# Re-pipelining of the attend phase: prefetch distances, per-buffer load semaphores and per-engine step order

A Trainium2 kernel in raw Bass, reviewed for correctness before it was run.

## The reference

~~~python
import numpy as np
import jax
import jax.numpy as jnp
def _softmax(x, axis=-1):
    return jax.nn.softmax(x, axis=axis)
def _gelu(x):
    return jax.nn.gelu(x, approximate=True)
def _silu(x):
    return jax.nn.silu(x)
def _sigmoid(x):
    return jax.nn.sigmoid(x)
def _layernorm(x, axis=-1, eps=1e-05):
    m = jnp.mean(x, axis=axis, keepdims=True)
    v = jnp.var(x, axis=axis, keepdims=True)
    return (x - m) / jnp.sqrt(v + eps)
def _scatter_add(tgt, idx, src, axis=0):
    return tgt.at[idx].add(src)
def _segment_sum(src, seg, n):
    return jax.ops.segment_sum(src, seg, n)
kernel_name = 'mk_gnn_preln_d1_gnn_r32_5a95ae'
def setup_inputs(seed: int=0):
    np.random.seed(seed)
    _w = jnp.asarray
    def _rec_inputs():
        import jax
        import jax.numpy as jnp
        _gk = jax.random.key(seed)
        x = -0.000202 + 1 * jax.random.normal(jax.random.fold_in(_gk, 1), (50000, 128), jnp.float32)
        src = jax.random.randint(jax.random.fold_in(_gk, 2), (50000,), 0, 50000, jnp.int32)
        dst = jax.random.randint(jax.random.fold_in(_gk, 3), (50000,), 0, 50000, jnp.int32)
        _o = jnp.argsort(dst, stable=True)
        src = src[_o]
        dst = dst[_o]
        return (x, src, dst)
    x, src, dst = _rec_inputs()
    def _L0_gnn_setup():
        import jax, jax.numpy as jnp
        import numpy as np
        N_NODES = 50000
        N_EDGES = 25000
        LATDIM = 128
        HEAD = 4
        key = jax.random.key(seed)
        k1, k2, k3, k4, k5, k6 = jax.random.split(key, 6)
        scale = 1.0 / np.sqrt(LATDIM)
        return {'embeds': jax.random.normal(k1, (N_NODES, LATDIM), dtype=jnp.float32), 'qW': jax.random.normal(k2, (LATDIM, LATDIM), dtype=jnp.float32) * scale, 'kW': jax.random.normal(k3, (LATDIM, LATDIM), dtype=jnp.float32) * scale, 'vW': jax.random.normal(k4, (LATDIM, LATDIM), dtype=jnp.float32) * scale, 'rows': jax.random.randint(k5, (N_EDGES,), 0, N_NODES, dtype=jnp.int32), 'cols': jax.random.randint(k6, (N_EDGES,), 0, N_NODES, dtype=jnp.int32)}
    _L0_gnn_all = _L0_gnn_setup()
    _L0_gnn_in = {k: v for k, v in _L0_gnn_all.items() if k in ('qW', 'kW', 'vW')}
    del _L0_gnn_all
    return {'x': x, 'src': src, 'dst': dst, 'L0_gnn_qW': _L0_gnn_in['qW'], 'L0_gnn_kW': _L0_gnn_in['kW'], 'L0_gnn_vW': _L0_gnn_in['vW']}
def reference(x, src, dst, L0_gnn_qW, L0_gnn_kW, L0_gnn_vW):
    import jax
    import jax.numpy as jnp
    def _L0_gnn_ref(embeds, qW, kW, vW, rows, cols):
        import jax, jax.numpy as jnp
        import numpy as np
        N_NODES = 50000
        N_EDGES = 25000
        LATDIM = 128
        HEAD = 4
        n_nodes, latdim = embeds.shape
        head_dim = latdim // HEAD
        rowEmb = embeds[rows]
        colEmb = embeds[cols]
        q = (rowEmb @ qW).reshape(-1, HEAD, head_dim)
        k = (colEmb @ kW).reshape(-1, HEAD, head_dim)
        v = (colEmb @ vW).reshape(-1, HEAD, head_dim)
        att = jnp.einsum('ehd,ehd->eh', q, k)
        att = jnp.clip(att, -10.0, 10.0)
        expAtt = jnp.exp(att)
        attNorm = jax.ops.segment_sum(expAtt, rows, num_segments=n_nodes)[rows]
        att = expAtt / (attNorm + 1e-08)
        res = (att[:, :, None] * v).reshape(-1, latdim)
        out = jax.ops.segment_sum(res, rows, num_segments=n_nodes)
        return out
    h = jnp.maximum(_layernorm(x, axis=-1), 0.0)
    x = x + _L0_gnn_ref(h, L0_gnn_qW, L0_gnn_kW, L0_gnn_vW, src, dst)
    return x
_drawn_inputs = setup_inputs
def setup_inputs(seed=0):
    import zlib
    import numpy as np
    out = dict(_drawn_inputs(seed))
    spreads = {}
    factors = {}
    for name, (base, spread) in spreads.items():
        noise = np.random.default_rng([zlib.crc32(name.encode()), seed]).standard_normal(out[name].shape)
        drawn = base * np.exp(spread * noise) if base else spread * noise
        out[name] = jnp.asarray(drawn.astype(out[name].dtype))
    for name, factor in factors.items():
        out[name] = (out[name] * factor).astype(out[name].dtype)
    return out
~~~

## The kernel before

This version passed the check below.

Parts that the change does not touch are left out, as marked.

~~~python
from contextlib import ExitStack
import concourse.bass as bass
from concourse import mybir
F32 = mybir.dt.float32
BF16 = mybir.dt.bfloat16
I32 = mybir.dt.int32
ALU = mybir.AluOpType
ACT = mybir.ActivationFunctionType
AX_X = mybir.AxisListType.X
LN_EPS = 1e-5
NORM_EPS = 1e-8
CLIP = 10.0
HEADS = 4
LANES = 125
EG = 8
BUCKET = 98
SLOTS = 128
def gnn_kernel(nc, x, src, dst, qW, kW, vW, out):
    N, D = x.shape
    E = src.shape[0]
    T = E // LANES
    HD = D // HEADS
    W = D + HEADS
    ROWS = N // LANES
    RB = 4
    FAR = 65536
    NB = 512
    NP = NB // 2
    DEEP = 4
    NHOT = 4
    FIELDS = 3
    COLS = -(-NB // FIELDS)
    GB = 3
    FAR_SLOT = float(1 << 20)
    NG = T // EG
    GN = 128 * EG
    ND = N // GN
    LAST = (N - ND * GN) // EG
    TAIL = N - (NP - 1) * 2 * BUCKET
    assert N <= NB * BUCKET and 0 < TAIL <= BUCKET and T % EG == 0 and (N - ND * GN) % EG == 0
    assert 2 * SLOTS <= 256 and FIELDS * 8 <= 24 and ND == NG - 2 and ND % GB == 0 and NP % DEEP == 0
    h_dram = nc.dram_tensor("h_rows", [N, D], F32, kind="Internal").ap()
    q_dram = nc.dram_tensor("q_rows", [NB * BUCKET, D], F32, kind="Internal").ap()
    slots = nc.dram_tensor("slots", [2 * NB * SLOTS, 1], I32, kind="Internal").ap()
    slot_rows = slots.rearrange("(c b s) o -> b c (s o)", b=128, s=SLOTS)
    acc = nc.dram_tensor("acc", [N, W], F32, kind="Internal").ap()
# ... lines 47 to 51 left out
    with ExitStack() as ctx:
        def sb(name, shape, dt=F32):
            return ctx.enter_context(nc.sbuf_tensor(name, shape, dt))
        def psum(name, shape):
            return ctx.enter_context(nc.psum_tensor(name, shape, F32))
        def sem(name):
            return ctx.enter_context(nc.semaphore(name))
        ident = sb("ident", [128, 128])
        before = sb("before", [128, 128])
        q_w = sb("q_w", [128, D])
        kv_w = sb("kv_w", [128, 2 * D])
        eps_col = sb("eps_col", [128, 1])
        src_i = sb("src_i", [LANES, T], I32)
# ... lines 65 to 73 left out
        iota_b = sb("iota_b", [LANES, COLS], BF16)
        iota_f = sb("iota_f", [128, BUCKET])
        upto = sb("upto", [LANES, 2, LANES], BF16)
        col_f = sb("col_f", [LANES, T])
# ... lines 78 to 121 left out
        a_h = sb("a_h", [SLOTS, DEEP, 2, D])
        a_q = sb("a_q", [BUCKET, DEEP, 2, D])
        a_x = sb("a_x", [BUCKET, DEEP, 2, D])
        a_hot = sb("a_hot", [SLOTS, DEEP, 2, BUCKET])
        a_T = sb("a_T", [128, 2, 4, 128])
        a_qe = sb("a_qe", [SLOTS, 2, 2, D])
        a_prod = sb("a_prod", [SLOTS, 2, 2, D])
        a_att = sb("a_att", [SLOTS, 2, 2, HEADS])
        a_clip = sb("a_clip", [SLOTS, 2, 2, HEADS])
        a_res = sb("a_res", [SLOTS, 2, 2, W])
        a_den = sb("a_den", [BUCKET, 2, 2, HEADS])
        a_inv = sb("a_inv", [BUCKET, 2, 2, HEADS])
        a_mean = sb("a_mean", [BUCKET, 2, 2, D])
        a_out = sb("a_out", [BUCKET, DEEP, 2, D])
        g_zero = sb("g_zero", [LANES, 20 * W])
        g_idx = sb("g_idx", [LANES, 2], I32)
# ... lines 138 to 158 left out
        p_count, p_hT, p_q = bank[0:2], bank[2:4], bank[4:6]
        p_kv, p_aT, p_qe, p_sum = bank[0:2], bank[2:4], bank[4:6], bank[6:8]
        s_in = sem("s_in")
        s_passed = sem("s_passed")
# ... lines 163 to 183 left out
        sn_stats = sem("sn_stats")
        sn_mv = sem("sn_mv")
        sn_ln = sem("sn_ln")
        sn_rstd = sem("sn_rstd")
        sn_bias = sem("sn_bias")
        sn_h = sem("sn_h")
        sn_hT = sem("sn_hT")
        sn_hTc = sem("sn_hTc")
        sn_q = sem("sn_q")
        sn_qc = sem("sn_qc")
        s_over = sem("s_over")
        s_osum = sem("s_osum")
        s_left = sem("s_left")
        s_slots = sem("s_slots")
        s_slotf = sem("s_slotf")
        s_slotT = sem("s_slotT")
        s_dec = sem("s_dec")
        s_dst = sem("s_dst")
        sa_idx = sem("sa_idx")
        sa_hot = sem("sa_hot")
        sa_T = sem("sa_T")
        sa_Tc = sem("sa_Tc")
        sa_kv = sem("sa_kv")
        sa_qe = sem("sa_qe")
        sa_qc = sem("sa_qc")
        sa_prod = sem("sa_prod")
        sa_att = sem("sa_att")
        sa_clip = sem("sa_clip")
        sa_exp = sem("sa_exp")
        sa_res = sem("sa_res")
        sa_sum = sem("sa_sum")
        sa_den = sem("sa_den")
        sa_inv = sem("sa_inv")
        sa_mean = sem("sa_mean")
        sa_out = sem("sa_out")
        se_put = [sem(f"se_put{b}") for b in range(GB)]
        sn_x = [sem(f"sn_x{b}") for b in range(GB)]
        sn_hout = [sem(f"sn_hout{b}") for b in range(GB)]
        sn_qout = [sem(f"sn_qout{b}") for b in range(GB)]
        sa_h = [sem(f"sa_h{b}") for b in range(DEEP)]
        sa_n = [sem(f"sa_n{b}") for b in range(DEEP)]
        sa_store = [sem(f"sa_store{b}") for b in range(DEEP)]
        sg_zero = sem("sg_zero")
        sg_cleared = sem("sg_cleared")
        sg_idx = sem("sg_idx")
        sg_gathered = sem("sg_gathered")
        sg_scattered = sem("sg_scattered")
        sg_stats = sem("sg_stats")
        sg_mv = sem("sg_mv")
        sg_ln = sem("sg_ln")
        sg_rstd = sem("sg_rstd")
        sg_norm = sem("sg_norm")
        sg_xT = sem("sg_xT")
        sg_hT = sem("sg_hT")
        sg_qkv = sem("sg_qkv")
        sg_q = sem("sg_q")
        sg_sb = sem("sg_sb")
        sg_sT = sem("sg_sT")
        sg_sel = sem("sg_sel")
        sg_cnt = sem("sg_cnt")
        sg_far = sem("sg_far")
        sg_to = sem("sg_to")
        sg_prod = sem("sg_prod")
        sg_att = sem("sg_att")
        sg_clip = sem("sg_clip")
        sg_exp = sem("sg_exp")
        sg_res = sem("sg_res")
        sg_agg = sem("sg_agg")
        sg_new = sem("sg_new")
        sf_done = sem("sf_done")
        sf_in = sem("sf_in")
        sf_r = sem("sf_r")
        sf_o = sem("sf_o")
        sf_out = sem("sf_out")
        block = ctx.enter_context(nc.Block())
        def hold(eng, semaphore, value):
            eng.wait_ge(semaphore, value)
            eng.sem_inc(s_passed, 1)
        def general_sync(sp):
            sp.wait_ge(sg_zero, 1)
            with sp.Fori(0, T // 20) as i:
# ... lines 265 to 292 left out
        def general_vector(dve):
# ... lines 294 to 330 left out
            with dve.Fori(0, ROWS // RB) as i:
# ... lines 332 to 336 left out
                for t in range(RB):
                    last = dve.tensor_tensor(f_o[:, t, :].rearrange("p (h d) -> p h d", h=HEADS),
                                             f_acc[:, t, 0:D].rearrange("p (h d) -> p h d", h=HEADS),
                                             f_r[:, t, :].unsqueeze(2).to_broadcast([LANES, HEADS, HD]), ALU.mult)
                last.then_inc(sf_o, 1)
                dve.wait_ge(sf_o, 2 * i + 1)
                dve.tensor_tensor(f_o[:], f_o[:], f_x[:], ALU.add).then_inc(sf_o, 1)
        def general_scalar(act):
            with act.Fori(0, T) as i:
                act.wait_ge(sg_mv, 2 * i + 2)
                act.activation(g_rstd[:, 0, :], g_mv[:, :, 1], ACT.Ln, bias=eps_col[0:LANES, :]).then_inc(sg_ln, 1)
                act.wait_ge(sg_ln, i + 1)
                act.activation(g_rstd[:, 1, :], g_rstd[:, 0, :], ACT.Exp, scale=-0.5).then_inc(sg_rstd, 1)
                act.wait_ge(sg_xT, i + 1)
                act.activation(g_hT[:], p_T[:, 0:2 * LANES].rearrange("p (k l) -> p k l", k=2),
# ... lines 352 to 354 left out
                act.wait_ge(sg_clip, i + 1)
                act.activation(g_res[:, D:W], g_att[:, 1, :], ACT.Exp).then_inc(sg_exp, 1)
        def general_tensor(pe):
            with pe.Fori(0, T) as i:
# ... lines 359 to 361 left out
                for k in range(2):
                    last = pe.transpose(p_T[:, k * LANES:(k + 1) * LANES], g_x[:, k, :], ident[0:LANES, 0:LANES])
                last.then_inc(sg_xT, 1)
                pe.wait_ge(sg_hT, i + 1)
                pe.matmul(p_qkv[0:LANES, 0:D], g_hT[:, 0, :], q_w[:], start=True, stop=True)
                pe.matmul(p_qkv[0:LANES, D:3 * D], g_hT[:, 1, :], kv_w[:], start=True, stop=True).then_inc(sg_qkv, 1)
                pe.wait_ge(sg_res, i + 1)
                pe.wait_ge(sg_sel, i + 1)
                pe.matmul(p_agg[0:LANES, 0:W], g_sel[:], g_res[:], start=True, stop=True).then_inc(sg_agg, 1)
        def need(eng, semaphore, value):
            if not isinstance(value, int) or value > 0:
                eng.wait_ge(semaphore, value)
        def steps(eng, step, first, lo, hi, last, period):
            for k in range(first, lo):
                step(k // period, k % period)
            with eng.Fori(lo // period, hi // period) as m:
                for b in range(period):
                    step(m, b)
            for k in range(hi, last):
                step(k // period, k % period)
        def later(m, b, by, period):
            q, r = divmod(b + by, period)
            return m + q, r, period * (m + q) + r
        def there(k, count):
            return not isinstance(k, int) or 0 <= k < count
        def node_rows(dram, g, parts):
            return dram[bass.ds(g * GN, parts * EG)].rearrange("(p r) d -> p r d", r=EG)
        def parts_of(g):
            return LAST if isinstance(g, int) and g == ND else 128
        def groups(eng, step, first=0, last=NG):
            steps(eng, step, first, GB, ND - GB, last, GB)
        def sort_sync(sp):
            def load(m, b, g):
                if there(g, ND + 1):
                    need(sp, sn_h, EG * (g - GB + 1))
                    parts = parts_of(g)
                    sp.dma_start(n_x[0:parts, b], node_rows(x, g, parts)).then_inc(sn_x[b], 16)
            def step(m, b):
                load(*later(m, b, 1, GB))
                m, b, g = later(m, b, -1, GB)
                if there(g, ND + 1):
                    parts = parts_of(g)
                    sp.wait_ge(sn_h, EG * g + EG)
                    sp.dma_start(node_rows(h_dram, g, parts), n_h[0:parts, b]).then_inc(sn_hout[b], 16)
                m, b, g = later(m, b, -1, GB)
                if there(g, ND + 1):
                    parts = parts_of(g)
                    sp.wait_ge(sn_qc, 2 * g + 2)
                    sp.dma_start(node_rows(q_dram, g, parts), n_q[0:parts, b]).then_inc(sn_qout[b], 16)
            load(0, 0, 0)
            groups(sp, step, last=NG + 1)
        def sort_pool(pool):
            pool.wait_ge(s_cleared, 16)
            def step(m, b):
                g = GB * m + b
                hold(pool, se_pay, g + 1)
                hold(pool, se_slot, g + 1)
                for j in range(EG):
                    pool.indirect_dma_start(slots, bass.IndirectOffsetOnAxis(ap=e_slot[:, b, j:j + 1], axis=0),
                                            e_pay[:, b, j:j + 1], None,
                                            bounds_check=2 * NB * SLOTS - 1, oob_is_err=False).then_inc(se_put[b], 16)
            groups(pool, step)
        def sort_vector(dve):
            def hot(t, j):
                need(dve, se_free, t - NHOT + 1)
                dve.tensor_scalar(e_hot[:, j % NHOT, :], iota_b[:], col_f[:, bass.ds(t, 1)], unit_f[:, bass.ds(t, 1)],
                                  ALU.is_equal, ALU.mult).then_inc(se_hot, 1)
            def slot_of(m, b, g, part):
# ... lines 430 to 448 left out
                if part == 6:
                    need(dve, se_put[b], 16 * EG * m)
                    dve.wait_ge(se_over, g + 1)
                    dve.wait_ge(se_in, g + 1)
                    dve.tensor_tensor(e_slot[:, b, :], e_in[:, b, :], over_f[:, at], ALU.add).then_inc(se_slot, 1)
            def step(m, b):
                g = GB * m + b
                m_p, b_p, g_p = later(m, b, -1, GB)
                for j in range(EG):
                    t = EG * g + j
                    if there(t + 1, T):
                        hot(t + 1, j + 1)
                    if there(g, ND + 1):
                        parts = parts_of(g)
                        if j == 0:
                            dve.wait_ge(sn_x[b], 16 * m + 16)
                        dve.bn_stats(n_stats[0:parts, b, j, :], n_x[0:parts, b, j, :]).then_inc(sn_stats, 1)
                    if there(g_p, ND + 1):
                        parts = parts_of(g_p)
                        if j == 1:
# ... lines 469 to 471 left out
                        if j == 4:
                            dve.wait_ge(sn_rstd, g_p + 1)
                            dve.scalar_tensor_tensor(n_bias[0:parts, b_p, :], n_mv[0:parts, b_p, :, 0], -1.0,
                                                     n_rstd[0:parts, b_p, :], ALU.mult, ALU.mult).then_inc(sn_bias, 1)
                    if there(g_p, NG):
                        slot_of(m_p, b_p, g_p, j)
                    if there(t, T):
                        need(dve, se_seen, t)
                        dve.wait_ge(se_counted, t + 1)
                        dve.tensor_tensor_reduce(e_skip[:], p_count[j % 2][0:LANES, 0:COLS], e_hot[:, j % NHOT, :], 1.0,
                                                 0.0, ALU.mult, ALU.add, e_raw[:, b, j:j + 1]).then_inc(se_seen, 1)
            hot(0, 0)
            groups(dve, step, last=NG + 1)
        def sort_scalar(act):
            def step(m, b):
                g = GB * m + b
                if there(g, NG):
                    need(act, se_put[b], 16 * EG * m)
                    act.activation(e_pay[:, b, :], pay_f[:, bass.ds(EG * g, EG)], ACT.Copy).then_inc(se_pay, 1)
                m1, b1, g1 = later(m, b, -1, GB)
                m2, b2, g2 = later(m, b, -2, GB)
                if there(g1, ND + 1):
                    parts = parts_of(g1)
                    act.wait_ge(sn_mv, EG * g1 + EG)
                    act.activation(n_ln[0:parts, b1, :], n_mv[0:parts, b1, :, 1], ACT.Ln,
                                   bias=eps_col[0:parts, :]).then_inc(sn_ln, 1)
                    act.wait_ge(sn_ln, g1 + 1)
                    act.activation(n_rstd[0:parts, b1, :], n_ln[0:parts, b1, :], ACT.Exp,
                                   scale=-0.5).then_inc(sn_rstd, 1)
                if there(g2, ND + 1):
                    parts = parts_of(g2)
                    for s in range(2):
                        need(act, sn_q, 2 * g2 + s - 1)
                        act.wait_ge(sn_hT, 2 * g2 + s + 1)
                        act.activation(n_hT[:, s, 0:4 * parts], p_hT[s][:, 0:4 * parts], ACT.Copy).then_inc(sn_hTc, 1)
                if there(g1, ND + 1):
                    parts = parts_of(g1)
                    need(act, sn_hout[b1], 16 * m1)
                    act.wait_ge(sn_bias, g1 + 1)
                    for j in range(EG):
                        act.activation(n_h[0:parts, b1, j, :], n_x[0:parts, b1, j, :], ACT.Relu,
                                       bias=n_bias[0:parts, b1, j:j + 1],
                                       scale=n_rstd[0:parts, b1, j:j + 1]).then_inc(sn_h, 1)
                if there(g2, ND + 1):
                    parts = parts_of(g2)
                    need(act, sn_qout[b2], 16 * m2)
                    for s in range(2):
                        act.wait_ge(sn_q, 2 * g2 + s + 1)
                        act.activation(n_q[0:parts, b2, 4 * s:4 * s + 4, :],
                                       p_q[s][0:parts, :].rearrange("p (r d) -> p r d", d=D),
                                       ACT.Copy).then_inc(sn_qc, 1)
            groups(act, step, last=NG + 1)
        def sort_tensor(pe):
            def count(t, j, part, wait_for, to_signal):
                pe.wait_ge(*wait_for)
                pe.matmul(p_count[j % 2][0:LANES, 0:COLS], upto[:, part, :], e_hot[:, j % NHOT, :], start=False,
                          stop=True, skip_group_check=True).then_inc(to_signal, 1)
            def step(m, b):
                g = GB * m + b
                m2, b2, g2 = later(m, b, -2, GB)
                dense = there(g2, ND + 1)
                parts = parts_of(g2)
                for j in range(EG):
                    t = EG * g + j
                    if there(t + 1, T):
                        count(t + 1, j + 1, 0, (se_hot, t + 2), se_counted)
                    if dense and j in (1, 2):
                        s = j - 1
                        need(pe, sn_hTc, 2 * g2 + s - 1)
                        pe.wait_ge(sn_h, EG * g2 + 4 * s + 4)
                        for i in range(4):
                            last = pe.transpose(p_hT[s][:, i * parts:(i + 1) * parts], n_h[0:parts, b2, 4 * s + i, :],
                                                ident[0:parts, 0:parts])
                        last.then_inc(sn_hT, 1)
                    if dense and j >= 4:
                        s = (j - 4) // 2
                        if j % 2 == 0:
                            need(pe, sn_qc, 2 * g2 + s - 1)
                            pe.wait_ge(sn_hTc, 2 * g2 + s + 1)
                        for i in range(j % 2 * 2, j % 2 * 2 + 2):
                            last = pe.matmul(p_q[s][0:parts, i * D:(i + 1) * D], n_hT[:, s, i * parts:(i + 1) * parts],
                                             q_w[:], start=True, stop=True)
                        if j % 2:
                            last.then_inc(sn_q, 1)
                    if there(t, T):
                        count(t, j, 1, (se_seen, t + 1), se_free)
            for c in range(2):
                pe.matmul(p_count[c][0:LANES, 0:COLS], upto[:, 0, :], zero_h[:], start=True, stop=True)
            count(0, 0, 0, (se_hot, 1), se_counted)
            groups(pe, step, last=NG + 1)
        def attend(eng, step, first=0, last=NP):
            steps(eng, step, first, 2 * DEEP, NP - DEEP, last, DEEP)
        def two_buckets(dram, k):
            return dram[bass.ds(k * 2 * BUCKET, 2 * BUCKET)].rearrange("(j n) d -> n j d", j=2)
        def attend_sync(sp):
            sp.dma_start(slot_i[:], slot_rows).then_inc(s_slots, 16)
            def step(m, b):
                k = DEEP * m + b
                if there(k, NP):
                    need(sp, sa_qe, k - DEEP + 1)
                    sp.dma_start(a_q[:, b], two_buckets(q_dram, k)).then_inc(sa_n[b], 16)
                    need(sp, sa_out, k - DEEP + 1)
                    if isinstance(k, int) and k == NP - 1:
                        sp.dma_start(a_x[0:TAIL, b, 0, :], x[N - TAIL:N]).then_inc(sa_n[b], 16)
                    else:
                        sp.dma_start(a_x[:, b], two_buckets(x, k)).then_inc(sa_n[b], 16)
                m, b, k = later(m, b, -3, DEEP)
                if there(k, NP):
                    sp.wait_ge(sa_out, k + 1)
                    if isinstance(k, int) and k == NP - 1:
                        sp.dma_start(out[N - TAIL:N], a_out[0:TAIL, b, 0, :]).then_inc(sa_store[b], 16)
                    else:
                        sp.dma_start(two_buckets(out, k), a_out[:, b]).then_inc(sa_store[b], 16)
            attend(sp, step, last=NP + 3)
            for b in range(DEEP):
                sp.wait_ge(sa_store[b], 16 * (NP // DEEP))
        def attend_pool(pool):
            for b in range(GB):
                pool.wait_ge(sn_hout[b], 16 * len(range(b, ND + 1, GB)))
            def step(m, b):
                k = DEEP * m + b
                if not isinstance(m, int) or m > 0:
                    hold(pool, sa_T, k - DEEP + 1)
                hold(pool, sa_idx, k + 1)
                for j in range(2):
                    pool.indirect_dma_start(a_h[:, b, j, :], None, h_dram,
                                            bass.IndirectOffsetOnAxis(ap=a_idx[:, b, j:j + 1], axis=0)
                                            ).then_inc(sa_h[b], 16)
            attend(pool, step)
        def attend_vector(dve):
            dve.wait_ge(s_slots, 16)
            dve.tensor_tensor(slot_f[:], slot_i[:, 0:NB // 128], slot_i[:, NB // 128:], ALU.add).then_inc(s_slotf, 1)
            dve.wait_ge(s_slotT, 1)
            dve.tensor_copy(pay_i[:], bank[6][:, 0:NB]).then_inc(s_dec, 1)
            dve.wait_ge(s_dec, 1)
            dve.tensor_scalar(dst_col[:], pay_i[:], 7, None, ALU.logical_shift_right).then_inc(s_dst, 1)
            dve.tensor_scalar(place_i[:], pay_i[:], 127, None, ALU.bitwise_and).then_inc(s_dec, 1)
            dve.wait_ge(s_dec, 2)
            dve.tensor_copy(place_col[:], place_i[:]).then_inc(s_dec, 1)
            dve.wait_ge(s_dec, 3)
            def step(m, b):
                k, c = DEEP * m + b, b % 2
                mh, bh, kh = later(m, b, 2, DEEP)
                mp, bp, kp = later(m, b, -1, DEEP)
                cp = bp % 2
                now, before_, ahead = there(k, NP), there(kp, NP), there(kh, NP)
                heads = "p j (h d) -> p (j h) d"
                if ahead:
                    need(dve, sa_sum, kh - DEEP + 1)
                    dve.tensor_tensor(a_hot[:, bh], iota_f[:].unsqueeze(1).to_broadcast([SLOTS, 2, BUCKET]),
                                      place_col[:, bass.ds(2 * kh, 2)].unsqueeze(2).to_broadcast([SLOTS, 2, BUCKET]),
                                      ALU.is_equal).then_inc(sa_hot, 1)
                if now:
                    dve.wait_ge(sa_kv, k + 1)
                    dve.wait_ge(sa_qc, k + 1)
                    dve.tensor_tensor(a_prod[:, c], p_kv[c][:].rearrange("p (j w) -> p j w", j=2)[:, :, 0:D],
                                      a_qe[:, c], ALU.mult).then_inc(sa_prod, 1)
                p_prev = p_sum[cp][0:BUCKET, 0:2 * W].rearrange("p (j w) -> p j w", j=2)
                if before_:
                    dve.wait_ge(sa_sum, kp + 1)
                    dve.tensor_scalar(a_den[:, cp], p_prev[:, :, D:W], NORM_EPS, None, ALU.add).then_inc(sa_den, 1)
                if now:
                    dve.wait_ge(sa_prod, k + 1)
                    dve.tensor_reduce(a_att[:, c].rearrange("p j h -> p (j h)"), a_prod[:, c].rearrange("p j (h d) -> p (j h) d", h=HEADS),
                                      AX_X, ALU.add).then_inc(sa_att, 1)
                if before_:
                    dve.wait_ge(sa_den, kp + 1)
                    dve.reciprocal(a_inv[:, cp], a_den[:, cp]).then_inc(sa_inv, 1)
                if now:
                    dve.wait_ge(sa_att, k + 1)
                    dve.tensor_scalar(a_clip[:, c], a_att[:, c], -CLIP, CLIP, ALU.max, ALU.min).then_inc(sa_clip, 1)
                if before_:
                    dve.wait_ge(sa_inv, kp + 1)
                    dve.tensor_tensor(a_mean[:, cp].rearrange("p j (h d) -> p j h d", h=HEADS),
                                      p_prev[:, :, 0:D].rearrange("p j (h d) -> p j h d", h=HEADS),
                                      a_inv[:, cp].unsqueeze(3).to_broadcast([BUCKET, 2, HEADS, HD]),
                                      ALU.mult).then_inc(sa_mean, 1)
                    dve.wait_ge(sa_n[bp], 32 * mp + 32)
                    need(dve, sa_store[bp], 16 * mp)
                    dve.wait_ge(sa_mean, kp + 1)
                    dve.tensor_tensor(a_out[:, bp], a_mean[:, cp], a_x[:, bp], ALU.add).then_inc(sa_out, 1)
                if now:
                    dve.wait_ge(sa_exp, k + 1)
                    dve.tensor_tensor(a_res[:, c, :, 0:D].rearrange("p j (h d) -> p j h d", h=HEADS),
                                      p_kv[c][:].rearrange("p (j w) -> p j w", j=2)[:, :, D:2 * D]
                                      .rearrange("p j (h d) -> p j h d", h=HEADS),
                                      a_res[:, c, :, D:W].unsqueeze(3).to_broadcast([SLOTS, 2, HEADS, HD]),
                                      ALU.mult).then_inc(sa_res, 1)
            attend(dve, step, first=-2, last=NP + 1)
        def attend_scalar(act):
            act.wait_ge(s_dst, 1)
            def step(m, b):
                k = DEEP * m + b
                if there(k, NP):
                    need(act, sa_sum, k - 1)
                    act.wait_ge(sa_clip, k + 1)
                    act.activation(a_res[:, b % 2, :, D:W], a_clip[:, b % 2], ACT.Exp).then_inc(sa_exp, 1)
                mi, bi, ki = later(m, b, 3, DEEP)
                if there(ki, NP):
                    need(act, sa_T, ki - DEEP + 1)
                    act.activation(a_idx[:, bi, :], dst_col[:, bass.ds(2 * ki, 2)], ACT.Copy).then_inc(sa_idx, 1)
                mq, bq, kq = later(m, b, 1, DEEP)
                if there(kq, NP):
                    need(act, sa_prod, kq - 1)
                    act.wait_ge(sa_qe, kq + 1)
                    act.activation(a_qe[:, bq % 2], p_qe[bq % 2][:, 0:2 * D].rearrange("p (j d) -> p j d", j=2),
                                   ACT.Copy).then_inc(sa_qc, 1)
                mh, bh, kh = later(m, b, 2, DEEP)
                if there(kh, NP):
                    need(act, sa_qe, kh - 1)
                    act.wait_ge(sa_T, kh + 1)
                    act.activation(a_T[:, bh % 2].rearrange("p a b -> p (a b)"), p_aT[bh % 2][:],
                                   ACT.Copy).then_inc(sa_Tc, 1)
            attend(act, step, first=-3)
        def attend_tensor(pe):
            pe.wait_ge(s_slotf, 1)
            for c in range(NB // 128):
                last = pe.transpose(bank[6][:, c * 128:(c + 1) * 128], slot_f[:, c, :], ident[:])
            last.then_inc(s_slotT, 1)
            def step(m, b):
                mh, bh, kh = later(m, b, 2, DEEP)
                if there(kh, NP):
                    need(pe, sa_Tc, kh - 1)
                    pe.wait_ge(sa_h[bh], 32 * mh + 32)
                    for j in range(2):
                        pe.transpose(p_aT[bh % 2][:, j * 128:(j + 1) * 128], a_h[:, bh, j, :], ident[:])
                    pe.wait_ge(sa_hot, kh + 1)
                    for j in range(2):
                        last = pe.transpose(p_aT[bh % 2][0:BUCKET, (2 + j) * 128:(3 + j) * 128], a_hot[:, bh, j, :], ident[:])
                    last.then_inc(sa_T, 1)
                mq, bq, kq = later(m, b, 1, DEEP)
                if there(kq, NP):
                    c = bq % 2
                    need(pe, sa_res, kq - 1)
                    pe.wait_ge(sa_Tc, kq + 1)
                    for j in range(2):
                        last = pe.matmul(p_kv[c][:, j * 2 * D:(j + 1) * 2 * D], a_T[:, c, j, :], kv_w[:],
                                         start=True, stop=True)
                    last.then_inc(sa_kv, 1)
                    need(pe, sa_qc, kq - 1)
                    pe.wait_ge(sa_n[bq], 32 * mq + 32)
                    for j in range(2):
                        last = pe.matmul(p_qe[c][:, j * D:(j + 1) * D], a_T[0:BUCKET, c, 2 + j, :], a_q[:, bq, j, :],
                                         start=True, stop=True)
                    last.then_inc(sa_qe, 1)
                k, c = DEEP * m + b, b % 2
                if there(k, NP):
                    need(pe, sa_mean, k - 1)
                    pe.wait_ge(sa_res, k + 1)
                    for j in range(2):
                        last = pe.matmul(p_sum[c][0:BUCKET, j * W:(j + 1) * W], a_hot[:, b, j, :],
                                         a_res[:, c, j, :], start=True, stop=True)
                    last.then_inc(sa_sum, 1)
            attend(pe, step, first=-2)
        def either(eng, general, fast):
            eng.wait_ge(s_over, 1)
            over = eng.value_load(over_i[0:1, 0:1], min_val=0, max_val=1)
            with eng.If(over > 0):
                general(eng)
            with eng.Else():
                fast(eng)
        @block.sync
        def _(sp):
            sp.dma_start(src_i[:], src_lanes).then_inc(s_in, 16)
            sp.dma_start(dst_i[:], dst_lanes).then_inc(s_in, 16)
            sp.dma_start(q_w[:], qW).then_inc(s_in, 16)
            sp.dma_start(kv_w[:, 0:D], kW).then_inc(s_in, 16)
            sp.dma_start(kv_w[:, D:2 * D], vW).then_inc(s_in, 16)
            sp.wait_ge(s_zero, 3)
            sp.dma_start(slot_rows, zero_i[:].rearrange("b (c s) -> b c s", s=SLOTS)).then_inc(s_cleared, 16)
            sp.dma_start(q_dram[N:NB * BUCKET], zero_q[0:(NB * BUCKET - N) // 2].rearrange("p (r d) -> p r d", r=2)
                         ).then_inc(s_qpad, 16)
            sort_sync(sp)
            sp.wait_ge(s_qpad, 16)
            for b in range(GB):
                sp.wait_ge(se_put[b], 16 * EG * len(range(b, NG, GB)))
                sp.wait_ge(sn_hout[b], 16 * len(range(b, ND + 1, GB)))
                sp.wait_ge(sn_qout[b], 16 * len(range(b, ND + 1, GB)))
            either(sp, general_sync, attend_sync)
        @block.gpsimd
        def _(pool):
            pool.memset(ident[:], 1.0).then_inc(s_const, 1)
            pool.memset(before[:], 1.0).then_inc(s_const, 1)
            pool.memset(upto_f[:], 1.0).then_inc(s_const, 1)
            pool.wait_ge(s_const, 3)
            pool.affine_select(out=ident[:], in_=ident[:], compare_op=ALU.is_equal, fill=0.0, base=0,
                               pattern=[[-1, 128]], channel_multiplier=1).then_inc(s_masks, 1)
            pool.affine_select(out=before[:], in_=before[:], compare_op=ALU.is_gt, fill=0.0, base=0,
                               pattern=[[-1, 128]], channel_multiplier=1).then_inc(s_masks, 1)
            pool.affine_select(out=upto_f[:, 0, :], in_=upto_f[:, 0, :], compare_op=ALU.is_gt, fill=0.0, base=0,
                               pattern=[[1, LANES]], channel_multiplier=-1).then_inc(s_masks, 1)
            pool.affine_select(out=upto_f[:, 1, :], in_=upto_f[:, 1, :], compare_op=ALU.is_ge, fill=0.0, base=0,
                               pattern=[[-1, LANES]], channel_multiplier=1).then_inc(s_masks, 1)
            pool.iota(iota_i[:], pattern=[[1, NB]], base=0, channel_multiplier=0).then_inc(s_iota, 1)
# ... lines 766 to 769 left out
        def _(dve):
# ... lines 771 to 786 left out
            then(dve.tensor_copy(iota_b[:], iota_i[0:LANES, 0:COLS]))
            then(dve.tensor_scalar(iota_f[:], iota_i[:, 0:BUCKET], 1.0, None, ALU.add))
            dve.wait_ge(s_in, 80)
            then(dve.tensor_copy(src_f[:], src_i[:]))
            then(dve.tensor_scalar(bucket_i[:], src_f[:], 1.0 / BUCKET, None, ALU.mult))
            then(dve.tensor_copy(bucket_f[:], bucket_i[:]))
            then(dve.scalar_tensor_tensor(place_f[:], bucket_f[:], -float(BUCKET), src_f[:], ALU.mult, ALU.add))
            for op, step_ in ((ALU.is_lt, 1.0), (ALU.is_ge, -1.0)):
                then(dve.tensor_scalar(fix_f[:], place_f[:], 0.0 if step_ > 0 else float(BUCKET), None, op))
                then(dve.scalar_tensor_tensor(bucket_f[:], fix_f[:], -step_, bucket_f[:], ALU.mult, ALU.add))
                then(dve.scalar_tensor_tensor(place_f[:], fix_f[:], step_ * BUCKET, place_f[:], ALU.mult, ALU.add))
            then(dve.tensor_scalar(fix_f[:], bucket_f[:], float(COLS), None, ALU.is_ge))
            then(dve.tensor_scalar(col_f[:], bucket_f[:], 2.0 * COLS, None, ALU.is_ge))
# ... lines 800 to 838 left out
        def _(pe):
            pe.wait_ge(s_ready, 1)
            sort_tensor(pe)
            pe.wait_ge(s_osum, 1)
            pe.matmul(bank[6][0:1, 0:1], osum_f[:], ones_f[:], start=True, stop=True).then_inc(s_left, 1)
            pe.wait_ge(sn_hTc, 2 * (ND + 1))
            pe.wait_ge(sn_qc, 2 * (ND + 1))
            either(pe, general_tensor, attend_tensor)
def kernel(x, src, dst, L0_gnn_qW, L0_gnn_kW, L0_gnn_vW):
# ... lines 848 to 853 left out
    for name, a in given.items():
        a = np.ascontiguousarray(a)
        arrays[f"in_{name}"] = a
        aps[name] = nc.dram_tensor(f"in_{name}", a.shape, mybir.dt.from_np(a.dtype), kind="ExternalInput").ap()
    out = nc.dram_tensor("out", list(x.shape), F32, kind="ExternalOutput").ap()
# ... lines 859 to 862 left out
~~~

## The change

The attend phase handles 256 bucket pairs through SP, Pool, Act, DVE and PE with four-deep buffers. The change splits the shared load semaphore `sa_n` into `sa_q` and `sa_x`. It issues `a_q` four steps ahead, `a_x` two ahead and the gather indices five ahead. It also reorders PE and Act so that the aggregation matmul trails by one step and the q expansion comes first, which should shorten the waits between engines.

~~~diff
--- before.py
+++ after.py
@@ -220,9 +220,10 @@
         sn_x = [sem(f"sn_x{b}") for b in range(GB)]
         sn_hout = [sem(f"sn_hout{b}") for b in range(GB)]
         sn_qout = [sem(f"sn_qout{b}") for b in range(GB)]
         sa_h = [sem(f"sa_h{b}") for b in range(DEEP)]
-        sa_n = [sem(f"sa_n{b}") for b in range(DEEP)]
+        sa_q = [sem(f"sa_q{b}") for b in range(DEEP)]
+        sa_x = [sem(f"sa_x{b}") for b in range(DEEP)]
         sa_store = [sem(f"sa_store{b}") for b in range(DEEP)]
         sg_zero = sem("sg_zero")
         sg_cleared = sem("sg_cleared")
         sg_idx = sem("sg_idx")
@@ -559,31 +560,33 @@
                 pe.matmul(p_count[c][0:LANES, 0:COLS], upto[:, 0, :], zero_h[:], start=True, stop=True)
             count(0, 0, 0, (se_hot, 1), se_counted)
             groups(pe, step, last=NG + 1)
         def attend(eng, step, first=0, last=NP):
-            steps(eng, step, first, 2 * DEEP, NP - DEEP, last, DEEP)
+            steps(eng, step, first, 2 * DEEP, NP - 2 * DEEP, last, DEEP)
         def two_buckets(dram, k):
             return dram[bass.ds(k * 2 * BUCKET, 2 * BUCKET)].rearrange("(j n) d -> n j d", j=2)
         def attend_sync(sp):
             sp.dma_start(slot_i[:], slot_rows).then_inc(s_slots, 16)
             def step(m, b):
-                k = DEEP * m + b
-                if there(k, NP):
-                    need(sp, sa_qe, k - DEEP + 1)
-                    sp.dma_start(a_q[:, b], two_buckets(q_dram, k)).then_inc(sa_n[b], 16)
-                    need(sp, sa_out, k - DEEP + 1)
-                    if isinstance(k, int) and k == NP - 1:
-                        sp.dma_start(a_x[0:TAIL, b, 0, :], x[N - TAIL:N]).then_inc(sa_n[b], 16)
+                mq, bq, kq = later(m, b, 4, DEEP)
+                if there(kq, NP):
+                    need(sp, sa_qe, kq - DEEP + 1)
+                    sp.dma_start(a_q[:, bq], two_buckets(q_dram, kq)).then_inc(sa_q[bq], 16)
+                mx, bx, kx = later(m, b, 2, DEEP)
+                if there(kx, NP):
+                    need(sp, sa_out, kx - DEEP + 1)
+                    if isinstance(kx, int) and kx == NP - 1:
+                        sp.dma_start(a_x[0:TAIL, bx, 0, :], x[N - TAIL:N]).then_inc(sa_x[bx], 16)
                     else:
-                        sp.dma_start(a_x[:, b], two_buckets(x, k)).then_inc(sa_n[b], 16)
-                m, b, k = later(m, b, -3, DEEP)
-                if there(k, NP):
-                    sp.wait_ge(sa_out, k + 1)
-                    if isinstance(k, int) and k == NP - 1:
-                        sp.dma_start(out[N - TAIL:N], a_out[0:TAIL, b, 0, :]).then_inc(sa_store[b], 16)
+                        sp.dma_start(a_x[:, bx], two_buckets(x, kx)).then_inc(sa_x[bx], 16)
+                mo, bo, ko = later(m, b, -2, DEEP)
+                if there(ko, NP):
+                    sp.wait_ge(sa_out, ko + 1)
+                    if isinstance(ko, int) and ko == NP - 1:
+                        sp.dma_start(out[N - TAIL:N], a_out[0:TAIL, bo, 0, :]).then_inc(sa_store[bo], 16)
                     else:
-                        sp.dma_start(two_buckets(out, k), a_out[:, b]).then_inc(sa_store[b], 16)
-            attend(sp, step, last=NP + 3)
+                        sp.dma_start(two_buckets(out, ko), a_out[:, bo]).then_inc(sa_store[bo], 16)
+            attend(sp, step, first=-4, last=NP + 2)
             for b in range(DEEP):
                 sp.wait_ge(sa_store[b], 16 * (NP // DEEP))
         def attend_pool(pool):
             for b in range(GB):
@@ -645,9 +648,9 @@
                     dve.tensor_tensor(a_mean[:, cp].rearrange("p j (h d) -> p j h d", h=HEADS),
                                       p_prev[:, :, 0:D].rearrange("p j (h d) -> p j h d", h=HEADS),
                                       a_inv[:, cp].unsqueeze(3).to_broadcast([BUCKET, 2, HEADS, HD]),
                                       ALU.mult).then_inc(sa_mean, 1)
-                    dve.wait_ge(sa_n[bp], 32 * mp + 32)
+                    dve.wait_ge(sa_x[bp], 16 * mp + 16)
                     need(dve, sa_store[bp], 16 * mp)
                     dve.wait_ge(sa_mean, kp + 1)
                     dve.tensor_tensor(a_out[:, bp], a_mean[:, cp], a_x[:, bp], ALU.add).then_inc(sa_out, 1)
                 if now:
@@ -660,14 +663,9 @@
             attend(dve, step, first=-2, last=NP + 1)
         def attend_scalar(act):
             act.wait_ge(s_dst, 1)
             def step(m, b):
-                k = DEEP * m + b
-                if there(k, NP):
-                    need(act, sa_sum, k - 1)
-                    act.wait_ge(sa_clip, k + 1)
-                    act.activation(a_res[:, b % 2, :, D:W], a_clip[:, b % 2], ACT.Exp).then_inc(sa_exp, 1)
-                mi, bi, ki = later(m, b, 3, DEEP)
+                mi, bi, ki = later(m, b, 5, DEEP)
                 if there(ki, NP):
                     need(act, sa_T, ki - DEEP + 1)
                     act.activation(a_idx[:, bi, :], dst_col[:, bass.ds(2 * ki, 2)], ACT.Copy).then_inc(sa_idx, 1)
                 mq, bq, kq = later(m, b, 1, DEEP)
@@ -675,21 +673,45 @@
                     need(act, sa_prod, kq - 1)
                     act.wait_ge(sa_qe, kq + 1)
                     act.activation(a_qe[:, bq % 2], p_qe[bq % 2][:, 0:2 * D].rearrange("p (j d) -> p j d", j=2),
                                    ACT.Copy).then_inc(sa_qc, 1)
+                k = DEEP * m + b
+                if there(k, NP):
+                    need(act, sa_sum, k - 1)
+                    act.wait_ge(sa_clip, k + 1)
+                    act.activation(a_res[:, b % 2, :, D:W], a_clip[:, b % 2], ACT.Exp).then_inc(sa_exp, 1)
                 mh, bh, kh = later(m, b, 2, DEEP)
                 if there(kh, NP):
-                    need(act, sa_qe, kh - 1)
+                    need(act, sa_kv, kh - 1)
                     act.wait_ge(sa_T, kh + 1)
                     act.activation(a_T[:, bh % 2].rearrange("p a b -> p (a b)"), p_aT[bh % 2][:],
                                    ACT.Copy).then_inc(sa_Tc, 1)
-            attend(act, step, first=-3)
+            attend(act, step, first=-5)
         def attend_tensor(pe):
             pe.wait_ge(s_slotf, 1)
             for c in range(NB // 128):
                 last = pe.transpose(bank[6][:, c * 128:(c + 1) * 128], slot_f[:, c, :], ident[:])
             last.then_inc(s_slotT, 1)
             def step(m, b):
+                mp, bp, kp = later(m, b, -1, DEEP)
+                if there(kp, NP):
+                    c = bp % 2
+                    need(pe, sa_mean, kp - 1)
+                    pe.wait_ge(sa_res, kp + 1)
+                    for j in range(2):
+                        last = pe.matmul(p_sum[c][0:BUCKET, j * W:(j + 1) * W], a_hot[:, bp, j, :],
+                                         a_res[:, c, j, :], start=True, stop=True)
+                    last.then_inc(sa_sum, 1)
+                mq, bq, kq = later(m, b, 1, DEEP)
+                if there(kq, NP):
+                    c = bq % 2
+                    need(pe, sa_qc, kq - 1)
+                    pe.wait_ge(sa_Tc, kq + 1)
+                    pe.wait_ge(sa_q[bq], 16 * mq + 16)
+                    for j in range(2):
+                        last = pe.matmul(p_qe[c][:, j * D:(j + 1) * D], a_T[0:BUCKET, c, 2 + j, :], a_q[:, bq, j, :],
+                                         start=True, stop=True)
+                    last.then_inc(sa_qe, 1)
                 mh, bh, kh = later(m, b, 2, DEEP)
                 if there(kh, NP):
                     need(pe, sa_Tc, kh - 1)
                     pe.wait_ge(sa_h[bh], 32 * mh + 32)
@@ -698,32 +720,15 @@
                     pe.wait_ge(sa_hot, kh + 1)
                     for j in range(2):
                         last = pe.transpose(p_aT[bh % 2][0:BUCKET, (2 + j) * 128:(3 + j) * 128], a_hot[:, bh, j, :], ident[:])
                     last.then_inc(sa_T, 1)
-                mq, bq, kq = later(m, b, 1, DEEP)
                 if there(kq, NP):
-                    c = bq % 2
                     need(pe, sa_res, kq - 1)
-                    pe.wait_ge(sa_Tc, kq + 1)
                     for j in range(2):
-                        last = pe.matmul(p_kv[c][:, j * 2 * D:(j + 1) * 2 * D], a_T[:, c, j, :], kv_w[:],
+                        last = pe.matmul(p_kv[bq % 2][:, j * 2 * D:(j + 1) * 2 * D], a_T[:, bq % 2, j, :], kv_w[:],
                                          start=True, stop=True)
                     last.then_inc(sa_kv, 1)
-                    need(pe, sa_qc, kq - 1)
-                    pe.wait_ge(sa_n[bq], 32 * mq + 32)
-                    for j in range(2):
-                        last = pe.matmul(p_qe[c][:, j * D:(j + 1) * D], a_T[0:BUCKET, c, 2 + j, :], a_q[:, bq, j, :],
-                                         start=True, stop=True)
-                    last.then_inc(sa_qe, 1)
-                k, c = DEEP * m + b, b % 2
-                if there(k, NP):
-                    need(pe, sa_mean, k - 1)
-                    pe.wait_ge(sa_res, k + 1)
-                    for j in range(2):
-                        last = pe.matmul(p_sum[c][0:BUCKET, j * W:(j + 1) * W], a_hot[:, b, j, :],
-                                         a_res[:, c, j, :], start=True, stop=True)
-                    last.then_inc(sa_sum, 1)
-            attend(pe, step, first=-2)
+            attend(pe, step, first=-2, last=NP + 1)
         def either(eng, general, fast):
             eng.wait_ge(s_over, 1)
             over = eng.value_load(over_i[0:1, 0:1], min_val=0, max_val=1)
             with eng.If(over > 0):
~~~

## The check

The check is the build for the chip, then a run in the instruction-level simulator with its race detector on. The run must end, and the outputs must be finite and agree with the reference within bounds. The ways it can end:

A. it passes
B. a data race: two accesses to the same memory (SBUF, PSUM or DRAM) that nothing orders, a PSUM bank conflict among them
C. a semaphore race: a wait that different increments can meet, or an increment or clear that is not ordered with a wait and can change what the wait sees
D. deadlock or hang: instructions wait on each other for ever, whether the build finds the cycle, the simulator stops, or the run times out
E. NaN or inf turns up in an output or on the way
F. wrong values: finite, but they differ from the reference by more than the check allows
G. a read of memory that was never written or still holds another tile's data, or an access out of bounds
H. the build refuses the kernel: no space, an operand or instruction that the hardware rules do not allow, or a check of the builder such as low-precision accumulation
I. the chip stops the program with an error

## The review, before the run

Constants: NP = 256, DEEP = 4. `steps` now runs k = first..7 statically, m = 2..61 in the loop (k = 8..247), then 248..last-1.

**Loop bounds.** The largest look-ahead is Act's `later(m, b, 5, DEEP)`. In the loop it reaches 247 + 5 = 252, inside NP. With the old upper bound it would have reached 256, so `NP - 2 * DEEP` is needed and sufficient. SP's last `kx` = 255 falls at k = 253, in the static tail, so the `TAIL` branch is taken. SP covers `kq` = 0 at k = -4 and `ko` = 255 at k = 257. Act covers `ki` = 0 at k = -5. PE covers `sum(255)` at k = 256 through `last=NP + 1`.

**a_q.** SP refills slot kq%4 after `need(sp, sa_qe, kq - DEEP + 1)`, so the product that read pair kq-4 is done. PE waits `sa_q[bq], 16 * mq + 16`, and exactly mq+1 loads have incremented that slot by then. Only one load per semaphore is in flight.

**a_x, a_out.** The refill waits `sa_out >= kx-3`, so `out(kx-4)` is done. DVE waits `16 * mp + 16` on `sa_x`, one load per visit. Stores wait `sa_out >= ko+1`, and DVE waits `sa_store >= 16*mp` before rewriting the slot. The final waits are 16·64 per slot. The tail pair reads stale but initialised `a_x` rows that are never stored.

**a_idx, a_h.** Act is five ahead with four slots. Index k+5 overwrites k+1 after `sa_T >= k+2`. That implies PE waited for gather k+1, so its indices were consumed. Pool's guards are unchanged.

**a_T.** This guard changed from `sa_qe` to `sa_kv`. PE now issues `qe(k)` first and `kv(k)` last, both reading `a_T` slot k%2. `need(act, sa_kv, kh - 1)` is `sa_kv >= k+1`, so the last reader is finished. Act has also waited on `sa_qe` for pair k itself, before `qc(k)`.

**kv without its own `sa_Tc` wait.** `kv(kq)` relies on `pe.wait_ge(sa_Tc, kq + 1)` earlier in the same step, under the same condition. This is safe.

**PSUM banks.**
- `p_kv`: `kv(k+1)` waits `sa_res >= k`, so both readers of pair k-1 are done.
- `p_qe`: waits `sa_qc >= k`.
- `p_aT`: waits `sa_Tc >= k+1`.
- `p_sum`: `sum(k-1)` waits `sa_mean >= k-2`, so `mean(k-3)` has left that bank.
- `bank[6]` from the slot decode is read by DVE before the first `sa_res`.

**a_hot, a_res, a_qe.** `hot(k+2)` waits `sum(k-2)`. `exp(k)` waits `sum(k-2)`. The `a_qe` write for k+1 waits `prod(k-1)`. All match the slot distances (4, 2, 2).

**Deadlock.** This deserves the least trust, because PE and Act were both reordered.
- PE step k needs `res(k-1)` (DVE k-1), `Tc(k+1)` (Act k-1), gather k+2 (index from Act k-3) and `hot(k+2)`, which is first in DVE step k and needs only `sum(k-2)` from PE k-1.
- Act step k needs `T(k+1)`, `qe(k+1)` early in PE k, `clip(k)` and `T(k+2)` from PE k.
- DVE step k needs `kv(k)` from PE k-1, `qc(k)` from Act k-1, `sum(k-1)` first in PE k, and `exp(k)` from Act k.
- `exp(k)` now follows `qc(k+1)`. That needs `qe(k+1)`, which PE issues before it blocks on `hot` or the gather.
- No edge returns to its own step.
- SP loads run at least three steps ahead of use, and each waits only on older pairs.
- The prologue holds too: PE at -2 transposes pair 0, and PE at -1 does `qe(0)`, transposes pair 1, then `kv(0)`.

**Resources and numerics.** Four more semaphores bring the total to roughly 120, against the 256 on the core (the Trainium skill overview), of which some are reserved. Shapes, dtypes and arithmetic are unchanged. A small residue is register use for the extra SP offsets, though `sort_sync` already uses three offsets per step.

Chances: A 91%, B 3%, C 1%, D 2%, E 0.5%, F 1%, G 0.5%, H 1%, I 0%.

Forecast: A.

## The result

The version passed the check.

## Which parts matter

Each of these was run through the same check:

- the change without its part at lines 664 to 681 (from `k = DEEP * m + b`) of the kernel before: passed the check

## Why

The attend phase holds because every reused buffer that passes between engines still has its last reader ordered ahead of the next write, and because the two reordered engines were moved consistently. Pair numbers below are those of step k.

**`a_T`, two slots.** Act copies pair k+2 over pair k. In the new PE order `kv(k)` is the last reader, and the new guard `need(act, sa_kv, kh - 1)` asks for k+1 increments, which includes it.

The run without lines 664 to 681 restores the old guard on `sa_qe`, the old place of the exp and the look-ahead of three, and it passes. So this guard is not what the pass depends on. The code gives another order. In both versions Act runs the exp of pair k before this copy, after `act.wait_ge(sa_clip, k + 1)`. DVE makes that clip after `prod(k)`, which stands behind `dve.wait_ge(sa_kv, k + 1)`. `kv(k)` has therefore finished either way.

**PE against Act.** In new Act code `act.wait_ge(sa_qe, kq + 1)` stands before the exp of pair k. In PE's step k, `sum(k-1)` comes first and `qe(k+1)` second, so `qe(k+1)` depends on `res(k-1)` and not on `res(k)`. With the sum at the top of the step, its lag of one step is what keeps this open.

With `sum(k)` at the top instead, PE would wait for `res(k)` before issuing `qe(k+1)`. DVE would wait for `exp(k)` before `res(k)`. Act would wait for `qe(k+1)` before `exp(k)`. That is a cycle (not run). `last=NP + 1` gives PE step 256, where `sum(255)` is issued.

**`a_idx`, four slots, five ahead.** Index k+5 overwrites index k+1. `need(act, sa_T, ki - DEEP + 1)` asks for k+2 transposed pairs. The transpose of pair k+1 had waited for `32 * mh + 32` on `sa_h[bh]`, so both gathers had used their indices. Reusing the slot before both gathers had used their indices could change an index under a gather (not run).

**Loop bounds.** The dynamic loop covers k = 8 to 247, so Act's largest index pair there is 252. With the old bound it would reach k = 251 and pair 256. `there` accepts any non-integer k, so the slice for pair 256 would name columns 512 and 513 of `dst_col`, past its end (not run). Now pairs above 252 fall in the static tail, where `there` cuts at 256.

**`a_q` and `a_x`.** Each slot has its own semaphore, with 16 per load and one load per visit. PE waits `16 * mq + 16` and DVE waits `16 * mp + 16`. Each reload waits for its last reader, through `sa_qe` or `sa_out`, so only one load per semaphore is in flight. A wait for 16 on the old shared `sa_n` could have been met by completions of the other load. The Trainium skill's DMA page describes that failure for transfers sharing a semaphore.

**PSUM.** `kv(k+1)` waits for `res(k-1)`, `qe(k+1)` for `qc(k-1)`, `T(k+2)` for `Tc(k)`, and `sum(k-1)` for `mean(k-3)`. Each matches the two banks in turn. `kv` has no `sa_Tc` wait of its own but follows the one before `qe` in the same step.

**Not settled.** The output shown does not say which branch of `either` the check's inputs took, and, apart from semaphore declarations, the change lies wholly in the fast branch. No run restores the old loop bound, the old PE order or the shared semaphore. No timing is shown.

## On a chip

The Trainium skill's PSUM page says that two engines touching one bank and quadrant at once raise a collision on the chip, so a chip run would test the bank handovers that the code guards with completion semaphores. Whether the longer prefetch distances make the phase faster is not shown by anything above.

## The review in hindsight

The forecast was right. The deciding step was listing, for PE, Act and DVE, what each step needs from the others, in particular "That needs `qe(k+1)`, which PE issues before it blocks on `hot` or the gather." Together with the entry that PE step k needs `res(k-1)`, not `res(k)`, that shows the later exp closes no cycle through `qe(k+1)`. The loop-bound count, which made `NP - 2 * DEEP` "needed and sufficient", closed the other serious risk.

One point was left out and one statement was loose. On `a_T` the review wrote "This guard changed from `sa_qe` to `sa_kv`" and showed that the new wait covers the last reader, which is right. It did not say that the slot is also protected another way: the run with the old guard passes. The chain from `sa_kv` through `prod`, `att` and `clip` to the exp, which Act runs before the copy, already orders `kv(k)` ahead of the overwrite.

"No edge returns to its own step" is also inexact. PE step k waits for `hot(k+2)` of DVE step k, and DVE step k waits for `sum(k-1)` of PE step k. The order inside the steps is what breaks this loop: `hot` is first in DVE and the sum is first in PE.

## What to carry to other kernels

When a software pipeline's steps are reordered, list for each engine the waits in code order and follow them round all engines, since the position inside a step can decide whether a cycle closes. Find the last reader of each rotating buffer again, but also look for indirect chains: the run here with the old guard passed, and the code shows such a chain. When a look-ahead grows, recompute the largest index the dynamic loop can reach. Give each buffer with a load in flight its own semaphore where a wait must prove that load alone and completions of another load could meet it.
